# Transformer layer with attention and mixture of experts in raw Bass: how the first attention units' projections wait for PSUM banks 6 and 7

A Trainium2 kernel in raw Bass, reviewed for correctness before it was run.

## The reference

~~~python
import numpy as np
import jax
import jax.numpy as jnp
def _softmax(x, axis=-1):
    return jax.nn.softmax(x, axis=axis)
def _gelu(x):
    return jax.nn.gelu(x, approximate=True)
def _silu(x):
    return jax.nn.silu(x)
def _sigmoid(x):
    return jax.nn.sigmoid(x)
def _layernorm(x, axis=-1, eps=1e-05):
    m = jnp.mean(x, axis=axis, keepdims=True)
    v = jnp.var(x, axis=axis, keepdims=True)
    return (x - m) / jnp.sqrt(v + eps)
def _scatter_add(tgt, idx, src, axis=0):
    return tgt.at[idx].add(src)
def _segment_sum(src, seg, n):
    return jax.ops.segment_sum(src, seg, n)
kernel_name = 'mk_prb_d1_jaxref_r8_b47a8b'
def setup_inputs(seed: int=0):
    np.random.seed(seed)
    _w = jnp.asarray
    def _L0_attn_setup():
        import jax, jax.numpy as jnp
        import numpy as np
        B, T, D_MODEL = (4, 256, 256)
        NUM_HEADS, HEAD_SIZE = (16, 128)
        MODEL_SIZE = 256
        key = jax.random.key(seed)
        ks = jax.random.split(key, 9)
        s = 0.02 / np.sqrt(D_MODEL)
        so = 0.02 / np.sqrt(NUM_HEADS * HEAD_SIZE)
        return {'query': jax.random.normal(ks[0], (B, T, D_MODEL), jnp.float32), 'w_q': jax.random.normal(ks[1], (D_MODEL, NUM_HEADS * HEAD_SIZE), jnp.float32) * s, 'b_q': jnp.zeros((NUM_HEADS * HEAD_SIZE,), jnp.float32), 'w_k': jax.random.normal(ks[2], (D_MODEL, NUM_HEADS * HEAD_SIZE), jnp.float32) * s, 'b_k': jnp.zeros((NUM_HEADS * HEAD_SIZE,), jnp.float32), 'w_v': jax.random.normal(ks[3], (D_MODEL, NUM_HEADS * HEAD_SIZE), jnp.float32) * s, 'b_v': jnp.zeros((NUM_HEADS * HEAD_SIZE,), jnp.float32), 'w_o': jax.random.normal(ks[4], (NUM_HEADS * HEAD_SIZE, MODEL_SIZE), jnp.float32) * so, 'b_o': jnp.zeros((MODEL_SIZE,), jnp.float32)}
    _L0_attn_in = _L0_attn_setup()
    def _L0_ffn_setup():
        import jax, jax.numpy as jnp
        import numpy as np
        TOP_K = 4
        key = jax.random.key(seed)
        ks = jax.random.split(key, 8)
        B, S, H = (1, 128, 256)
        E, I = (60, 176)
        I_SH = 704
        s = 0.02
        return {'hidden_states': jax.random.normal(ks[0], (B, S, H), jnp.float32), 'gate_w': jax.random.normal(ks[1], (E, H), jnp.float32) * s, 'shared_gate_w': jax.random.normal(ks[2], (1, H), jnp.float32) * s, 'w13': jax.random.normal(ks[3], (E, 2 * I, H), jnp.float32) * s, 'w2': jax.random.normal(ks[4], (E, H, I), jnp.float32) * s, 'se_gate_up_w': jax.random.normal(ks[5], (2 * I_SH, H), jnp.float32) * s, 'se_down_w': jax.random.normal(ks[6], (H, I_SH), jnp.float32) * s}
    _L0_ffn_in = _L0_ffn_setup()
    _d = {'L0_attn_query': _L0_attn_in['query'], 'L0_attn_w_q': _L0_attn_in['w_q'], 'L0_attn_b_q': _L0_attn_in['b_q'], 'L0_attn_w_k': _L0_attn_in['w_k'], 'L0_attn_b_k': _L0_attn_in['b_k'], 'L0_attn_w_v': _L0_attn_in['w_v'], 'L0_attn_b_v': _L0_attn_in['b_v'], 'L0_attn_w_o': _L0_attn_in['w_o'], 'L0_attn_b_o': _L0_attn_in['b_o'], 'L0_ffn_gate_w': _L0_ffn_in['gate_w'], 'L0_ffn_shared_gate_w': _L0_ffn_in['shared_gate_w'], 'L0_ffn_w13': _L0_ffn_in['w13'], 'L0_ffn_w2': _L0_ffn_in['w2'], 'L0_ffn_se_gate_up_w': _L0_ffn_in['se_gate_up_w'], 'L0_ffn_se_down_w': _L0_ffn_in['se_down_w']}
    _x0 = _d['L0_attn_query']
    _d['L0_attn_query'] = jax.random.normal(jax.random.fold_in(jax.random.key(seed), 1), (2, 512, 256), dtype=_x0.dtype)
    del _x0
    return _d
def reference(L0_attn_query, L0_attn_w_q, L0_attn_b_q, L0_attn_w_k, L0_attn_b_k, L0_attn_w_v, L0_attn_b_v, L0_attn_w_o, L0_attn_b_o, L0_ffn_gate_w, L0_ffn_shared_gate_w, L0_ffn_w13, L0_ffn_w2, L0_ffn_se_gate_up_w, L0_ffn_se_down_w):
    def _L0_attn_ref(query, w_q, b_q, w_k, b_k, w_v, b_v, w_o, b_o):
        import jax, jax.numpy as jnp
        import numpy as np
        B, T, D_MODEL = (4, 256, 256)
        NUM_HEADS, HEAD_SIZE = (16, 128)
        MODEL_SIZE = 256
        B_, T_, _ = query.shape
        q = (query @ w_q + b_q).reshape(B_, T_, NUM_HEADS, HEAD_SIZE)
        k = (query @ w_k + b_k).reshape(B_, T_, NUM_HEADS, HEAD_SIZE)
        v = (query @ w_v + b_v).reshape(B_, T_, NUM_HEADS, HEAD_SIZE)
        logits = jnp.einsum('bthd,bThd->bhtT', q, k) * jax.lax.rsqrt(jnp.float32(HEAD_SIZE))
        i = jnp.arange(T_, dtype=jnp.int32)[:, None]
        j = jnp.arange(T_, dtype=jnp.int32)
        mask = (i >= j).astype(logits.dtype)
        logits = logits - 10000000000.0 * (1.0 - mask)
        weights = jax.nn.softmax(logits, axis=-1)
        attn = jnp.einsum('bhtT,bThd->bthd', weights, v).reshape(B_, T_, NUM_HEADS * HEAD_SIZE)
        out = attn @ w_o + b_o
        return out
    def _L0_ffn_ref(hidden_states, gate_w, shared_gate_w, w13, w2, se_gate_up_w, se_down_w):
        import jax, jax.numpy as jnp
        import numpy as np
        TOP_K = 4
        orig_shape = hidden_states.shape
        E, H = gate_w.shape
        I = w2.shape[2]
        x = hidden_states.reshape(-1, H)
        M = x.shape[0]
        gu = x @ se_gate_up_w.T
        I_sh = se_down_w.shape[1]
        shared = jax.nn.silu(gu[:, :I_sh]) * gu[:, I_sh:] @ se_down_w.T
        shared = shared * jax.nn.sigmoid(x @ shared_gate_w.T)
        logits = x @ gate_w.T
        probs = jax.nn.softmax(logits.astype(jnp.float32), axis=-1)
        weights, sel = jax.lax.top_k(probs, TOP_K)
        cw = jnp.zeros((M, E), jnp.float32).at[jnp.arange(M)[:, None], sel].add(weights)
        def step(acc, ews):
            w13_e, w2_e, cw_e = ews
            gu_e = x @ w13_e.T
            h = jax.nn.silu(gu_e[:, :I]) * gu_e[:, I:]
            return (acc + cw_e[:, None] * (h @ w2_e.T), None)
        sparse, _ = jax.lax.scan(step, jnp.zeros((M, H), jnp.float32), (w13, w2, cw.T))
        return (shared + sparse).reshape(orig_shape)
    x = L0_attn_query
    xn = _layernorm(x, axis=-1)
    x = x + _L0_attn_ref(xn, L0_attn_w_q, L0_attn_b_q, L0_attn_w_k, L0_attn_b_k, L0_attn_w_v, L0_attn_b_v, L0_attn_w_o, L0_attn_b_o) + _L0_ffn_ref(xn, L0_ffn_gate_w, L0_ffn_shared_gate_w, L0_ffn_w13, L0_ffn_w2, L0_ffn_se_gate_up_w, L0_ffn_se_down_w)
    return x
_drawn_inputs = setup_inputs
def setup_inputs(seed=0):
    import zlib
    import numpy as np
    out = dict(_drawn_inputs(seed))
    spreads = {'L0_attn_b_q': (0.0, 2.0),
     'L0_attn_b_k': (0.0, 2.0),
     'L0_attn_b_v': (0.0, 2.0),
     'L0_attn_b_o': (0.0, 0.42)}
    factors = {'L0_attn_w_q': 200.0,
     'L0_attn_w_k': 187.139,
     'L0_attn_w_v': 189.397,
     'L0_attn_w_o': 8.0,
     'L0_ffn_gate_w': 8.0,
     'L0_ffn_shared_gate_w': 8.0,
     'L0_ffn_w13': 8.0,
     'L0_ffn_w2': 8.0,
     'L0_ffn_se_gate_up_w': 4.03,
     'L0_ffn_se_down_w': 4.037}
    for name, (base, spread) in spreads.items():
        noise = np.random.default_rng([zlib.crc32(name.encode()), seed]).standard_normal(out[name].shape)
        drawn = base * np.exp(spread * noise) if base else spread * noise
        out[name] = jnp.asarray(drawn.astype(out[name].dtype))
    for name, factor in factors.items():
        out[name] = (out[name] * factor).astype(out[name].dtype)
    return out
~~~

## The kernel before

This version failed with a data race:

~~~text
PsumBankConflict: PSUM bank conflict (core 0): PE WRITE(bank6) and the earlier DVE READ(bank6) both use PSUM bank 6, partitions 0-31, and nothing orders them: the earlier instruction is DVE instruction #420 and engine PE is only synchronized with DVE instructions through #418. Two engines may not access one 2048-byte PSUM bank within the same 32-partition quadrant at the same time, reads included and whether or not their bytes overlap (here partitions 0-127 on DVE and 0-127 on PE): the bank is one single-ported RAM per partition and the hardware does not arbitrate. On trn2 the NEFF runs to completion and NRT reports TRAINIUM_NC_ERROR_TYPE_PSUM_COLLISION (NRT_EXEC_COMPLETED_WITH_ERR, code 1004), a colliding read can return corrupted data and a colliding Activation or DVE write is mostly dropped; measured for every pairing of a PE write, an Activation read or write and a DVE read or write in one block, clean across quadrants and across banks. Order the two with a semaphore wait, or put them on different banks. (neuron-cc's scheduler fences such pairs, in a pass concourse does not run; Tile serializes the accesses to each PSUM bank.)
Prior Instruction I-3272 : DVE TensorTensor out=[dt.float32@v_sb_set+256:[[2048, 128], [1, 256]]] in=[dt.float32@bank6_set+256:[[512, 128], [1, 256]], dt.float32@bv_sb_set:[[2048, 128], [1, 256]]] op=AluOpType.add  update:S[a_vs]++1
[cut]
~~~

~~~python
from contextlib import ExitStack
import concourse.bass as bass
from concourse import mybir
F32 = mybir.dt.float32
BF16 = mybir.dt.bfloat16
I32 = mybir.dt.int32
U32 = mybir.dt.uint32
ALU = mybir.AluOpType
ACT = mybir.ActivationFunctionType
AX = mybir.AxisListType
P = 128
BATCH, SEQ, D = 2, 512, 256
TOK = BATCH * SEQ
TT = TOK // P
QT = SEQ // P
HC = D // P
NH, HD = 16, 128
UNITS = BATCH * NH
E, TOPK, I = 60, 4, 176
IH = I // 2
SHARED = 4
SCALE = float(HD) ** -0.5
MASKED = -1e10
EPS = 1e-5
TILES = (TOK * TOPK + E * (P - 1)) // P
RING = 4
ROUND = 1.5 * 2 ** 23
P_AT = {0: 0, 2: 128, 1: 512, 3: 768}
PT_AT = {0: 0, 1: 512, 3: 896, 2: 1024}
PCOLS = 1280
def wait(eng, sem, value):
    if isinstance(value, int) and value <= 0:
        return
    eng.wait_ge(sem, value)
def layer_kernel(nc, x, w_qk, w_v, w_o, b_v, b_o, gates, w_up, w_down, out):
    with ExitStack() as ctx:
        def sb(name, shape, dt=F32):
            return ctx.enter_context(nc.sbuf_tensor(name, shape, dt))
        def sem(name):
            return ctx.enter_context(nc.semaphore(name))
        x_slots = nc.dram_tensor("x_slots", [TILES * P, D], F32)
        y_slots = nc.dram_tensor("y_slots", [TILES * P, D], F32)
        banks = [ctx.enter_context(nc.psum_tensor(f"bank{k}", [P, 512], F32)) for k in range(8)]
        ident = sb("ident", [P, P])
        identb = sb("identb", [P, P], BF16)
        maskb = sb("maskb", [P, P], BF16)
        earlier = sb("earlier", [P, P], BF16)
        upto = sb("upto", [P, P], BF16)
        onesb = sb("onesb", [P, P], BF16)
        iota_e = sb("iota_e", [P, E])
        iota_p = sb("iota_p", [P, 1])
        zeros = sb("zeros", [P, TILES * D // 8])
        x_sb = sb("x_sb", [P, TT, D])
        xn = sb("xn", [P, TT, D])
        xnT = sb("xnT", [P, HC, TOK])
        acc = sb("acc", [P, TT, D])
        moe = sb("moe", [P, TT, D])
        bo_sb = sb("bo_sb", [P, D])
        bv_sb = sb("bv_sb", [P, NH * HD])
        stats = sb("stats", [P, TT, 6])
        mv = sb("mv", [P, TT, 2])
        rstd = sb("rstd", [P, TT])
        vareps = sb("vareps", [P, TT])
        root = sb("root", [P, TT])
        gates_sb = sb("gates_sb", [P, HC, E + 1])
        lmax = sb("lmax", [P, TT])
        shifted = sb("shifted", [P, TT, E])
        probs = sb("probs", [P, TT, E])
        psum_e = sb("psum_e", [P, TT])
        top = sb("top", [P, TT, 8])
        topi = sb("topi", [P, TT, 8], U32)
        topf = sb("topf", [P, TT, 8])
        onehot = sb("onehot", [P, TOPK, TT, E])
        pair = sb("pair", [P, 2, TT, E])
        chosen = sb("chosen", [P, TT, E], BF16)
        ntile = sb("ntile", [E, P])
        ntileb = sb("ntileb", [E, P], BF16)
        ends = sb("ends", [P, E])
        base = sb("base", [P, E])
        place = sb("place", [P, TT, E])
        slotf = sb("slotf", [P, TOPK, TT])
        slot = sb("slot", [P, TOPK, TT], I32)
        owner = sb("owner", [P, 1])
        ownerb = sb("ownerb", [P, 1], BF16)
        owners = sb("owners", [1, P], I32)
        sgate = sb("sgate", [P, TT])
        wup_sh = sb("wup_sh", [P, SHARED, HC * 2 * I])
        wdn_sh = sb("wdn_sh", [IH, SHARED, 2 * D])
        x_t = sb("x_t", [P, RING, D])
        wup = sb("wup", [P, RING, HC * 2 * I])
        wdn = sb("wdn", [IH, RING, 2 * D])
        xT = sb("xT", [P, 2, HC * P])
        sil = sb("sil", [P, 2, I])
        hid = sb("hid", [P, 2, I])
        hT = sb("hT", [IH, 2, 2 * P])
        y_sb = sb("y_sb", [P, RING, D])
        got = sb("got", [P, 4, D])
        part = sb("part", [P, D])
        wqk_sb = sb("wqk_sb", [P, 2, 2 * HC * HD + 2])
        wv_sb = sb("wv_sb", [P, HC * 2 * HD])
        wo_sb = sb("wo_sb", [P, 2, D])
        qT = sb("qT", [P, SEQ])
        kT = sb("kT", [P, SEQ])
        v_sb = sb("v_sb", [P, 2, QT, 2 * HD])
        prob = sb("prob", [P, PCOLS])
        probT = sb("probT", [P, PCOLS])
        oT = sb("oT", [P, SEQ])
        nmax = sb("nmax", [P, 2, QT])
        sums = sb("sums", [P, 2, QT])
        rsum = sb("rsum", [P, 2, QT])
        ld_x, ld_gates, ld_bias, ld_shared = sem("ld_x"), sem("ld_gates"), sem("ld_bias"), sem("ld_shared")
        zeroed, scattered, out_st = sem("zeroed"), sem("scattered"), sem("out_st")
        ld_tile = [sem(f"ld_tile{k}") for k in range(RING)]
        y_st = [sem(f"y_st{k}") for k in range(RING)]
        fetched = [sem(f"fetched{k}") for k in range(4)]
        ld_qk = [sem(f"ld_qk{k}") for k in range(2)]
        ld_o = [sem(f"ld_o{k}") for k in range(2)]
        ld_v = sem("ld_v")
        const0, const1, const2 = sem("const0"), sem("const1"), sem("const2")
        dve_chain, xn_rdy = sem("dve_chain"), sem("xn_rdy")
        var_rdy, root_rdy = sem("var_rdy"), sem("root_rdy")
        xnT_ps, xnT_rdy, acc_init = sem("xnT_ps"), sem("xnT_rdy"), sem("acc_init")
        gate_ps, sg_exp = sem("gate_ps"), sem("sg_exp")
        rt_shift, rt_exp, rt_chosen, rt_ntile, rt_owner = (
            sem("rt_" + n) for n in ("shift", "exp", "chosen", "ntile", "owner"))
        count_ps, start_ps, owner_ps = sem("count_ps"), sem("start_ps"), sem("owner_ps")
        slots_rdy, owners_rdy, sgate_rdy = sem("slots_rdy"), sem("owners_rdy"), sem("sgate_rdy")
        s_h, s_sil, s_hid, s_hTp, s_hT, s_y, s_acc = (
            sem("s_" + n) for n in ("h", "sil", "hid", "hTp", "hT", "y", "acc"))
        e_xTp, e_xT, e_h, e_sil, e_hid, e_hTp, e_hT, e_y, e_yc = (
            sem("e_" + n) for n in ("xTp", "xT", "h", "sil", "hid", "hTp", "hT", "y", "yc"))
        scaled, summed = sem("scaled"), sem("summed")
        a_q, a_k, a_v, a_qs, a_ks, a_vs = (sem("a_" + n) for n in ("q", "k", "v", "qs", "ks", "vs"))
        a_s, a_max, a_exp, a_tp, a_pt, a_ptd, a_pv, a_ot = (
            sem("a_" + n) for n in ("s", "max", "exp", "tp", "pt", "ptd", "pv", "ot"))
        a_rs, a_out, a_acc = sem("a_rs"), sem("a_out"), sem("a_acc")
        total = sem("total")
        block = ctx.enter_context(nc.Block())
        @block.sync
        def _(sp):
            sp.dma_start(x_sb[:, :, :], x.rearrange("(t p) d -> p t d", p=P)).then_inc(ld_x, 16)
            sp.dma_start(gates_sb[:, :, :], gates).then_inc(ld_gates, 16)
            sp.dma_start(bo_sb[:, :], b_o.to_broadcast([P, D])).then_inc(ld_bias, 16)
            sp.dma_start(bv_sb[:, :], b_v.to_broadcast([P, NH * HD])).then_inc(ld_bias, 16)
            sp.dma_start(wup_sh[:, :, :], w_up[E:E + SHARED].rearrange("s p n -> p s n")).then_inc(ld_shared, 16)
            sp.dma_start(wdn_sh[:, :, :], w_down[E:E + SHARED].rearrange("s p n -> p s n")).then_inc(ld_shared, 16)
            wait(sp, owners_rdy, 1)
            wait(sp, scattered, 16 * TOPK * TT)
            def load_tile(i, k):
                wait(sp, e_xTp, i - RING + 1)
                wait(sp, e_h, i - RING + 1)
                wait(sp, e_y, i - RING + 1)
                e = sp.value_load(owners[0:1, bass.ds(i, 1)], min_val=0, max_val=E - 1)
                sp.dma_start(x_t[:, k, :], x_slots[bass.ds(i * P, P), :]).then_inc(ld_tile[k], 16)
                sp.dma_start(wup[:, k, :], w_up[bass.ds(e, 1)].rearrange("s p n -> p (s n)")).then_inc(ld_tile[k], 16)
                sp.dma_start(wdn[:, k, :], w_down[bass.ds(e, 1)].rearrange("s p n -> p (s n)")).then_inc(ld_tile[k], 16)
            for i in range(RING):
                load_tile(i, i)
            with sp.Fori(1, TILES // RING) as n:
                for k in range(RING):
                    load_tile(n * RING + k, k)
            for i in range(TILES // RING * RING, TILES):
                load_tile(i, i % RING)
            def load_pair(n):
                for h in range(2):
                    wait(sp, a_k, 4 * n - 1 + h)
                    sp.dma_start(wqk_sb[:, h, :], w_qk[bass.ds(2 * n + h, 1)].rearrange("s p n -> p (s n)")).then_inc(ld_qk[h], 16)
                    if h == 0:
                        wait(sp, a_v, 4 * n)
                        sp.dma_start(wv_sb[:, :], w_v[bass.ds(n, 1)].rearrange("s p n -> p (s n)")).then_inc(ld_v, 16)
                for h in range(2):
                    wait(sp, a_out, 2 * (4 * n - 1 + h))
                    sp.dma_start(wo_sb[:, h, :], w_o[bass.ds(2 * n + h, 1)].rearrange("s p n -> p (s n)")).then_inc(ld_o[h], 16)
            load_pair(0)
            with sp.Fori(1, NH // 2) as n:
                load_pair(n)
            for t in range(TT):
                wait(sp, total, t + 1)
                sp.dma_start(out[t * P:(t + 1) * P, :], acc[:, t, :]).then_inc(out_st, 16)
            wait(sp, out_st, 16 * TT)
        def combine(pool, n):
            t, j = divmod(n, TOPK)
            weight = top[:, t, j:j + 1]
            sums_before = (TOPK - 1) * t + max(j - 1, 0)
            wait(pool, fetched[n % 4], 16 * (n // 4 + 1))
            wait(pool, summed, sums_before)
            into = moe[:, t, :] if j == 0 else part[:, :]
            pool.tensor_scalar(into, got[:, n % 4, :], weight, None, ALU.mult).then_inc(scaled, 1)
            if j:
                wait(pool, scaled, n + 1)
                pool.tensor_tensor(moe[:, t, :], moe[:, t, :], part[:, :], ALU.add).then_inc(summed, 1)
        @block.gpsimd
        def _(pool):
            pool.memset(zeros[:, :], 0.0).then_inc(const0, 1)
            pool.memset(ident[:, :], 0.0).then_inc(const1, 1)
            pool.memset(identb[:, :], 0.0).then_inc(const1, 1)
            pool.memset(maskb[:, :], 0.0).then_inc(const1, 1)
            pool.memset(earlier[:, :], 1.0).then_inc(const1, 1)
            pool.memset(upto[:, :], 1.0).then_inc(const1, 1)
            pool.memset(onesb[:, :], 1.0).then_inc(const1, 1)
            wait(pool, const1, 6)
            for m in (ident, identb):
                pool.affine_select(out=m[:, :], in_=m[:, :], compare_op=ALU.not_equal, fill=1.0,
                                   base=0, pattern=[[-1, P]], channel_multiplier=1).then_inc(const2, 1)
            pool.affine_select(out=maskb[:, :], in_=maskb[:, :], compare_op=ALU.is_ge, fill=MASKED / SCALE,
                               base=0, pattern=[[-1, P]], channel_multiplier=1).then_inc(const2, 1)
            pool.affine_select(out=earlier[:, :], in_=earlier[:, :], compare_op=ALU.is_ge, fill=0.0,
                               base=-1, pattern=[[1, P]], channel_multiplier=-1).then_inc(const2, 1)
            pool.affine_select(out=upto[:, :], in_=upto[:, :], compare_op=ALU.is_ge, fill=0.0,
                               base=0, pattern=[[1, P]], channel_multiplier=-1).then_inc(const2, 1)
            pool.iota(iota_e[:, :], pattern=[[1, E]], base=0, channel_multiplier=0, allow_small_or_imprecise_dtypes=True).then_inc(const2, 1)
            pool.iota(iota_p[:, :], pattern=[[1, 1]], base=0, channel_multiplier=1, allow_small_or_imprecise_dtypes=True).then_inc(const2, 1)
            wait(pool, zeroed, 16 * 8)
            wait(pool, slots_rdy, 1)
            for t in range(TT):
                for j in range(TOPK):
                    pool.indirect_dma_start(
                        out=x_slots[:, :], out_offset=bass.IndirectOffsetOnAxis(ap=slot[:, j, t:t + 1], axis=0),
                        in_=xn[:, t, :], in_offset=None).then_inc(scattered, 16)
            for k in range(RING):
                wait(pool, y_st[k], 16 * ((TILES - 1 - k) // RING + 1))
            n = 0
            for t in range(TT):
                for j in range(TOPK):
                    wait(pool, scaled, n - 3)
                    pool.indirect_dma_start(
                        out=got[:, n % 4, :], out_offset=None, in_=y_slots[:, :],
                        in_offset=bass.IndirectOffsetOnAxis(ap=slot[:, j, t:t + 1], axis=0)).then_inc(fetched[n % 4], 16)
                    if n >= 2:
                        combine(pool, n - 2)
                    n += 1
            for m in (n - 2, n - 1):
                combine(pool, m)
        @block.tensor
        def _(pe):
            wait(pe, const2, 7)
            for n in range(2 * HC):
                c, g = n % HC, n // HC
                for m in range(4):
                    t = 4 * g + m
                    wait(pe, xn_rdy, t + 1)
                    ins = pe.transpose(banks[n][:, m * P:(m + 1) * P], xn[:, t, c * P:(c + 1) * P], ident[:, :])
                ins.then_inc(xnT_ps, 1)
            wait(pe, xnT_rdy, 4)
            wait(pe, ld_gates, 16)
            for t in range(TT):
                for c in range(HC):
                    ins = pe.matmul(banks[4][:, t * 64:t * 64 + E + 1], xnT[:, c, t * P:(t + 1) * P],
                                    gates_sb[:, c, :], start=c == 0, stop=c == HC - 1)
            ins.then_inc(gate_ps, 1)
            wait(pe, rt_chosen, 1)
            for t in range(TT):
                for s in range(t + 1):
                    pe.matmul(banks[5][:, t * E:(t + 1) * E], (earlier if s == t else onesb)[:, :],
                              chosen[:, s, :], start=s == 0, stop=s == t)
            for t in range(TT):
                ins = pe.matmul(banks[6][0:E, 0:P], chosen[:, t, :], onesb[:, :], start=t == 0, stop=t == TT - 1)
            ins.then_inc(count_ps, 1)
            wait(pe, rt_ntile, 1)
            pe.matmul(banks[7][:, 0:E], ntileb[:, :], earlier[0:E, 0:E], start=True, stop=True)
            pe.matmul(banks[7][:, 64:64 + E], ntileb[:, :], upto[0:E, 0:E], start=True, stop=True).then_inc(start_ps, 1)
            wait(pe, rt_owner, 1)
            pe.matmul(banks[6][0:1, 0:P], ownerb[:, :], identb[:, :], start=True, stop=True).then_inc(owner_ps, 1)
            wait(pe, ld_shared, 32)
            last = SHARED * TT - 1
            def s_step(k, q, t):
                up = not isinstance(k, int) or k < last
                if up:
                    q1, t1 = (q + 1, 0) if t == TT - 1 else (q, t + 1)
                    wait(pe, s_sil, k)
                    wait(pe, s_hid, k)
                    for c in range(HC):
                        ins = pe.matmul(banks[t1 % 2][:, 0:2 * I], xnT[:, c, t1 * P:(t1 + 1) * P],
                                        wup_sh[:, bass.ds(q1, 1), c * 2 * I:(c + 1) * 2 * I].rearrange("p a n -> p (a n)"),
                                        start=c == 0, stop=c == HC - 1)
                    ins.then_inc(s_h, 1)
                if not isinstance(k, int) or 0 <= k <= last:
                    wait(pe, s_hid, k + 1)
                    wait(pe, s_hT, k - 1)
                    for c in range(2):
                        ins = pe.transpose(banks[2 + t % 2][0:IH, c * P:(c + 1) * P],
                                           hid[:, t % 2, c * IH:(c + 1) * IH], ident[:, :])
                    ins.then_inc(s_hTp, 1)
                if not isinstance(k, int) or k >= 1:
                    q0, t0 = (q - 1, TT - 1) if t == 0 else (q, t - 1)
                    wait(pe, s_hT, k)
                    wait(pe, s_acc, k - 2)
                    for c in range(2):
                        ins = pe.matmul(banks[6 + t0 % 2][:, 0:D], hT[:, t0 % 2, c * P:(c + 1) * P],
                                        wdn_sh[:, bass.ds(q0, 1), c * D:(c + 1) * D].rearrange("p a n -> p (a n)"),
                                        start=c == 0, stop=c == 1)
                    ins.then_inc(s_y, 1)
            wait(pe, owners_rdy, 1)
            wait(pe, sgate_rdy, 1)
            run_shared(pe, s_step)
            wait(pe, s_acc, last + 1)
            def e_step(i, j):
                static = isinstance(i, int)
                if not static or 0 <= i + 1 < TILES:
                    k, b = (j + 1) % RING, (j + 1) % 2
                    wait(pe, e_xT, i + 2)
                    wait(pe, e_sil, i)
                    wait(pe, e_hid, i)
                    for c in range(HC):
                        ins = pe.matmul(banks[b][:, 0:2 * I], xT[:, b, c * P:(c + 1) * P],
                                        wup[:, k, c * 2 * I:(c + 1) * 2 * I], start=c == 0, stop=c == HC - 1)
                    ins.then_inc(e_h, 1)
                if not static or 0 <= i < TILES:
                    wait(pe, e_hid, i + 1)
                    wait(pe, e_hT, i - 1)
                    for c in range(2):
                        ins = pe.transpose(banks[2 + j % 2][0:IH, c * P:(c + 1) * P],
                                           hid[:, j % 2, c * IH:(c + 1) * IH], ident[:, :])
                    ins.then_inc(e_hTp, 1)
                if not static or 0 <= i + 2 < TILES:
                    k, b = (j + 2) % RING, j % 2
                    if static:
                        wait(pe, ld_tile[k], 48 * ((i + 2) // RING + 1))
                    else:
                        wait(pe, ld_tile[k], 48 * (1 + (j + 2) // RING) + (i - j) * (48 // RING))
                    wait(pe, e_xT, i + 1)
                    for c in range(HC):
                        ins = pe.transpose(banks[4 + b][:, c * P:(c + 1) * P], x_t[:, k, c * P:(c + 1) * P], ident[:, :])
                    ins.then_inc(e_xTp, 1)
                if not static or 0 <= i - 1 < TILES:
                    k, b = (j - 1) % RING, (j - 1) % 2
                    wait(pe, e_hT, i)
                    wait(pe, e_yc, i - 2)
                    for c in range(2):
                        ins = pe.matmul(banks[6 + b][:, 0:D], hT[:, b, c * P:(c + 1) * P],
                                        wdn[:, k, c * D:(c + 1) * D], start=c == 0, stop=c == 1)
                    ins.then_inc(e_y, 1)
            run_tiles(pe, e_step)
            wait(pe, e_yc, TILES)
            def project(u, j, n):
                h, b = j % 2, j // 2
                wait(pe, ld_qk[h], 16 * n + 16)
                for which, done in ((0, a_q), (1, a_k)):
                    wait(pe, a_acc, 2 * (u - 3) + 1 + which)
                    for c in range(HC):
                        at = (which * HC + c) * HD
                        ins = pe.matmul(banks[6 + which][:, :], wqk_sb[:, h, at:at + HD],
                                        xnT[:, c, b * SEQ:(b + 1) * SEQ], start=c == 0, stop=c == HC - 1)
                    ins.then_inc(done, 1)
                if h == 0:
                    wait(pe, ld_v, 16 * n + 16)
                    for g in range(2):
                        wait(pe, (a_qs, a_ks)[g], u + 1)
                        for m in range(2):
                            t = b * QT + 2 * g + m
                            for c in range(HC):
                                ins = pe.matmul(banks[6 + g][:, m * 2 * HD:(m + 1) * 2 * HD],
                                                xnT[:, c, t * P:(t + 1) * P],
                                                wv_sb[:, c * 2 * HD:(c + 1) * 2 * HD], start=c == 0, stop=c == HC - 1)
                        ins.then_inc(a_v, 1)
            def scores(u):
                wait(pe, a_qs, u + 1)
                wait(pe, a_ks, u + 1)
                wait(pe, a_exp, 3 * u)
                wait(pe, a_pt, 2 * u)
                for q, bank, at in ((0, 0, 0), (2, 0, P), (1, 1, 0), (3, 2, 0)):
                    keys = (q + 1) * P
                    pe.matmul(banks[bank][:, at:at + keys], qT[:, q * P:(q + 1) * P], kT[:, 0:keys],
                              start=True, stop=False)
                    ins = pe.matmul(banks[bank][:, at + q * P:at + keys], identb[:, :], maskb[:, :],
                                    start=False, stop=True)
                    if q:
                        ins.then_inc(a_s, 1)
            def transposes(u):
                wait(pe, a_exp, 3 * u + 3)
                wait(pe, a_pt, 2 * u)
                wait(pe, a_ptd, u)
                for bank, at, keys in ((3, 0, (0,)), (4, 0, (1, 3)), (1, 2 * P, (2,))):
                    for k in keys:
                        for q in range(k, QT):
                            ins = pe.transpose(banks[bank][:, at:at + P],
                                               prob[:, P_AT[q] + k * P:P_AT[q] + (k + 1) * P], ident[:, :])
                            at += P
                    ins.then_inc(a_tp, 1)
            def output(u, j, n):
                h = j % 2
                wait(pe, a_ot, u + 1)
                wait(pe, ld_o[h], 16 * n + 16)
                for g in range(2):
                    if isinstance(u, int) and u + 2 >= UNITS:
                        wait(pe, a_acc, 2 * u - 1 + g)
                    elif h == 0:
                        wait(pe, a_vs, u + 3 + g)
                    else:
                        wait(pe, (a_qs, a_ks)[g], u + 3)
                    for m in range(2):
                        q = 2 * g + m
                        ins = pe.matmul(banks[6 + g][:, m * D:(m + 1) * D], oT[:, q * P:(q + 1) * P],
                                        wo_sb[:, h, :], start=True, stop=True)
                    ins.then_inc(a_out, 1)
            def weigh(u, j):
                h, b = j % 2, j // 2
                wait(pe, a_pt, 2 * u + 2)
                wait(pe, a_ptd, u + 1)
                wait(pe, a_vs, u + 2 - h)
                wait(pe, a_ot, u)
                for k in range(QT):
                    ins = pe.matmul(banks[5][:, k * P:SEQ], v_sb[:, b, k, h * HD:(h + 1) * HD],
                                    probT[:, PT_AT[k]:PT_AT[k] + SEQ - k * P], start=k == 0, stop=k == QT - 1)
                ins.then_inc(a_pv, 1)
            def a_step(u, j, n):
                if exists(u + 1, UNITS):
                    project(u + 1, (j + 1) % 4, n + (j == 3))
                if exists(u, UNITS):
                    transposes(u)
                if exists(u - 1, UNITS):
                    output(u - 1, (j - 1) % 4, n - (j == 0))
                if exists(u + 1, UNITS):
                    scores(u + 1)
                if exists(u, UNITS):
                    weigh(u, j)
            run_units(pe, a_step)
        @block.scalar
        def _(act):
            wait(act, const0, 1)
            flat = x_slots.rearrange("(p r) d -> p (r d)", p=P)
            width = TILES * D // 8
            for k in range(8):
                act.dma_start(flat[:, k * width:(k + 1) * width], zeros[:, :]).then_inc(zeroed, 16)
            wait(act, var_rdy, 1)
            act.activation(root[:, :], vareps[:, :], ACT.Sqrt).then_inc(root_rdy, 1)
            for n in range(2 * HC):
                c, g = n % HC, n // HC
                wait(act, xnT_ps, n + 1)
                act.activation(xnT[:, c, g * 4 * P:(g + 1) * 4 * P], banks[n][:, :], ACT.Copy).then_inc(xnT_rdy, 1)
            wait(act, rt_shift, 1)
            act.activation(probs[:, :, :], shifted[:, :, :], ACT.Exp).then_inc(rt_exp, 1)
            logits = banks[4][:, :].rearrange("p (t e) -> p t e", e=64)
            act.activation(sgate[:, :], logits[:, :, E:E + 1].rearrange("p t a -> p (t a)"), ACT.Exp,
                           scale=-1.0).then_inc(sg_exp, 1)
            def s_step(k, t):
                if exists(k + 1, SHARED * TT):
                    b = (t + 1) % 2
                    wait(act, s_h, k + 2)
                    wait(act, s_hid, k)
                    act.activation(sil[:, b, :], banks[b][:, 0:I], ACT.Silu).then_inc(s_sil, 1)
                if exists(k, SHARED * TT):
                    b = t % 2
                    wait(act, s_hTp, k + 1)
                    wait(act, s_y, k - 1)
                    act.activation(hT[:, b, :], banks[2 + b][0:IH, 0:2 * P], ACT.Copy).then_inc(s_hT, 1)
            run_shared(act, lambda k, q, t: s_step(k, t))
            def e_step(i, j):
                if exists(i + 1, TILES):
                    b = (j + 1) % 2
                    wait(act, e_h, i + 2)
                    wait(act, e_hid, i)
                    act.activation(sil[:, b, :], banks[b][:, 0:I], ACT.Silu).then_inc(e_sil, 1)
                if exists(i, TILES):
                    b = j % 2
                    wait(act, e_hTp, i + 1)
                    wait(act, e_y, i - 1)
                    act.activation(hT[:, b, :], banks[2 + b][0:IH, 0:2 * P], ACT.Copy).then_inc(e_hT, 1)
                if exists(i - 2, TILES):
                    k = (j - 2) % RING
                    wait(act, e_yc, i - 1)
                    act.dma_start(y_slots[bass.ds((i - 2) * P, P), :], y_sb[:, k, :]).then_inc(y_st[k], 16)
            run_tiles(act, e_step)
            def a_step(u, j, n):
                if exists(u + 1, UNITS):
                    h = (j + 1) % 2
                    wait(act, a_k, u + 2)
                    wait(act, a_s, 3 * (u + 1))
                    act.activation(kT[:, :], banks[7][:, :], ACT.Identity,
                                   bias=wqk_sb[:, h, 4 * HD + 1:4 * HD + 2]).then_inc(a_ks, 1)
                if exists(u, UNITS):
                    wait(act, a_tp, 3 * u + 1)
                    wait(act, a_pv, u)
                    act.activation(probT[:, 0:SEQ], banks[3][:, :], ACT.Copy).then_inc(a_pt, 1)
                    wait(act, a_tp, 3 * u + 3)
                    act.activation(probT[:, 2 * SEQ:PCOLS], banks[1][:, 2 * P:SEQ], ACT.Copy).then_inc(a_pt, 1)
                if exists(u + 1, UNITS):
                    b = (j + 1) % 2
                    wait(act, a_tp, 3 * (u + 1))
                    for q, bank, at in ((0, 0, 0), (2, 0, P), (1, 1, 0), (3, 2, 0)):
                        wait(act, a_max, 3 * (u + 1) + 1 + bank)
                        keys = (q + 1) * P
                        ins = act.activation(prob[:, P_AT[q]:P_AT[q] + keys], banks[bank][:, at:at + keys], ACT.Exp,
                                             bias=nmax[:, b, q:q + 1], accum_out=sums[:, b, q:q + 1])
                        if q:
                            ins.then_inc(a_exp, 1)
                if exists(u, UNITS):
                    wait(act, a_pv, u + 1)
                    wait(act, a_out, 2 * u)
                    act.activation(oT[:, :], banks[5][:, :], ACT.Copy).then_inc(a_ot, 1)
            run_units(act, a_step)
        @block.vector
        def _(dve):
            chain = [0]
            def link(ins):
                chain[0] += 1
                ins.then_inc(dve_chain, 1)
                wait(dve, dve_chain, chain[0])
            wait(dve, ld_x, 16)
            for t in range(TT):
                ins = dve.bn_stats(stats[:, t, :], x_sb[:, t, :])
            link(ins)
            for t in range(TT):
                ins = dve.bn_aggr(mv[:, t, :], stats[:, t, :])
            link(ins)
            dve.tensor_scalar(vareps[:, :], mv[:, :, 1], EPS, None, ALU.add).then_inc(var_rdy, 1)
            wait(dve, root_rdy, 1)
            link(dve.reciprocal(rstd[:, :], root[:, :]))
            link(dve.tensor_tensor(root[:, :], rstd[:, :], rstd[:, :], ALU.mult))
            link(dve.tensor_tensor(root[:, :], root[:, :], vareps[:, :], ALU.mult))
            link(dve.tensor_scalar(root[:, :], root[:, :], -0.5, 1.5, ALU.mult, ALU.add))
            link(dve.tensor_tensor(rstd[:, :], rstd[:, :], root[:, :], ALU.mult))
            for t in range(TT):
                dve.tensor_scalar(xn[:, t, :], x_sb[:, t, :], mv[:, t, 0:1], rstd[:, t:t + 1],
                                  ALU.subtract, ALU.mult).then_inc(xn_rdy, 1)
            wait(dve, ld_bias, 32)
            dve.tensor_tensor(acc[:, :, :], x_sb[:, :, :], bo_sb[:, None, :].to_broadcast([P, TT, D]),
                              ALU.add).then_inc(acc_init, 1)
            logits = banks[4][:, :].rearrange("p (t e) -> p t e", e=64)[:, :, 0:E]
            over = [P, TT, E]
            wait(dve, gate_ps, 1)
            wait(dve, const2, 7)
            link(dve.tensor_reduce(lmax[:, :], logits, AX.X, ALU.max))
            dve.tensor_tensor(shifted[:, :, :], logits, lmax[:, :, None].to_broadcast(over), ALU.subtract).then_inc(rt_shift, 1)
            wait(dve, rt_exp, 1)
            link(dve.tensor_reduce(psum_e[:, :], probs[:, :, :], AX.X, ALU.add))
            link(dve.reciprocal(psum_e[:, :], psum_e[:, :]))
            link(dve.tensor_tensor(probs[:, :, :], probs[:, :, :], psum_e[:, :, None].to_broadcast(over), ALU.mult))
            for t in range(TT):
                ins = dve.max(top[:, t, :], probs[:, t, :])
            link(ins)
            for t in range(TT):
                ins = dve.max_index(topi[:, t, :], top[:, t, :], probs[:, t, :])
            link(ins)
            link(dve.tensor_copy(topf[:, :, :], topi[:, :, :]))
            for j in range(TOPK):
                ins = dve.tensor_tensor(onehot[:, j], iota_e[:, None, :].to_broadcast(over),
                                        topf[:, :, j:j + 1].to_broadcast(over), ALU.is_equal)
            link(ins)
            for j in range(2):
                ins = dve.tensor_tensor(pair[:, j], onehot[:, 2 * j], onehot[:, 2 * j + 1], ALU.add)
            link(ins)
            dve.tensor_tensor(chosen[:, :, :], pair[:, 0], pair[:, 1], ALU.add).then_inc(rt_chosen, 1)
            wait(dve, count_ps, 1)
            link(dve.tensor_scalar(ntile[:, :], banks[6][0:E, 0:P], float(P - 1), 1.0 / P, ALU.add, ALU.mult))
            link(dve.tensor_scalar(ntile[:, :], ntile[:, :], -(P - 1) / (2.0 * P), ROUND, ALU.add, ALU.add))
            dve.tensor_scalar(ntileb[:, :], ntile[:, :], ROUND, None, ALU.subtract).then_inc(rt_ntile, 1)
            wait(dve, start_ps, 1)
            link(dve.tensor_scalar(ends[:, :], banks[7][:, 64:64 + E], iota_p[:, 0:1], None, ALU.is_le))
            link(dve.tensor_reduce(owner[:, :], ends[:, :], AX.X, ALU.add))
            dve.tensor_scalar(ownerb[:, :], owner[:, :], float(E - 1), None, ALU.min).then_inc(rt_owner, 1)
            link(dve.tensor_scalar(base[:, :], banks[7][:, 0:E], float(P), None, ALU.mult))
            link(dve.tensor_tensor(place[:, :, :], banks[5][:, 0:TT * E].rearrange("p (t e) -> p t e", e=E),
                                   base[:, None, :].to_broadcast(over), ALU.add))
            for j in range(TOPK):
                link(dve.tensor_tensor(pair[:, j % 2], onehot[:, j], place[:, :, :], ALU.mult))
                link(dve.tensor_reduce(slotf[:, j, :], pair[:, j % 2], AX.X, ALU.add))
            dve.tensor_copy(slot[:, :, :], slotf[:, :, :]).then_inc(slots_rdy, 1)
            wait(dve, owner_ps, 1)
            dve.tensor_copy(owners[:, :], banks[6][0:1, 0:P]).then_inc(owners_rdy, 1)
            wait(dve, sg_exp, 1)
            link(dve.tensor_scalar(sgate[:, :], sgate[:, :], 1.0, None, ALU.add))
            dve.reciprocal(sgate[:, :], sgate[:, :]).then_inc(sgate_rdy, 1)
            wait(dve, sgate_rdy, 1)
            wait(dve, acc_init, 1)
            def s_step(k, t):
                if exists(k + 1, SHARED * TT):
                    b = (t + 1) % 2
                    wait(dve, s_sil, k + 2)
                    wait(dve, s_hTp, k)
                    dve.tensor_tensor(hid[:, b, :], sil[:, b, :], banks[b][:, I:2 * I], ALU.mult).then_inc(s_hid, 1)
                if exists(k - 1, SHARED * TT):
                    b, t0 = (t - 1) % 2, (t - 1) % TT
                    wait(dve, s_y, k)
                    wait(dve, s_acc, k - TT)
                    dve.scalar_tensor_tensor(out=acc[:, t0, :], in0=banks[6 + b][:, 0:D], scalar=sgate[:, t0:t0 + 1],
                                             in1=acc[:, t0, :], op0=ALU.mult, op1=ALU.add).then_inc(s_acc, 1)
            run_shared(dve, lambda k, q, t: s_step(k, t))
            def e_step(i, j):
                if exists(i + 1, TILES):
                    b = (j + 1) % 2
                    wait(dve, e_sil, i + 2)
                    wait(dve, e_hTp, i)
                    dve.tensor_tensor(hid[:, b, :], sil[:, b, :], banks[b][:, I:2 * I], ALU.mult).then_inc(e_hid, 1)
                if exists(i + 2, TILES):
                    b = j % 2
                    wait(dve, e_xTp, i + 3)
                    wait(dve, e_h, i + 1)
                    dve.tensor_copy(xT[:, b, :], banks[4 + b][:, 0:HC * P]).then_inc(e_xT, 1)
                if exists(i - 1, TILES):
                    b, k = (j - 1) % 2, (j - 1) % RING
                    wait(dve, e_y, i)
                    if isinstance(i, int):
                        wait(dve, y_st[k], 16 * ((i - 1) // RING))
                    else:
                        wait(dve, y_st[k], (i - j) * (16 // RING) - (16 if j == 0 else 0))
                    dve.tensor_copy(y_sb[:, k, :], banks[6 + b][:, 0:D]).then_inc(e_yc, 1)
            run_tiles(dve, e_step)
            def a_step(u, j, n):
                if exists(u + 1, UNITS):
                    j1, n1 = (j + 1) % 4, n + (j == 3)
                    h, b = j1 % 2, j1 // 2
                    wait(dve, a_q, u + 2)
                    wait(dve, a_s, 3 * (u + 1))
                    dve.tensor_scalar(qT[:, :], banks[6][:, :], wqk_sb[:, h, 4 * HD:4 * HD + 1], SCALE,
                                      ALU.add, ALU.mult).then_inc(a_qs, 1)
                    if h == 0:
                        wait(dve, a_pv, u - 1)
                        bias = bv_sb[:, bass.ds(n1 * 2 * HD, 2 * HD)]
                        for g in range(2):
                            wait(dve, a_v, u + 2 + g)
                            for m in range(2):
                                ins = dve.tensor_tensor(v_sb[:, b, 2 * g + m, :], banks[6 + g][:, m * 2 * HD:(m + 1) * 2 * HD],
                                                        bias, ALU.add)
                            ins.then_inc(a_vs, 1)
                if exists(u, UNITS):
                    wait(dve, a_tp, 3 * u + 2)
                    wait(dve, a_pv, u)
                    dve.tensor_copy(probT[:, SEQ:2 * SEQ], banks[4][:, :]).then_inc(a_ptd, 1)
                    wait(dve, a_exp, 3 * u + 3)
                    dve.reciprocal(rsum[:, j % 2, :], sums[:, j % 2, :]).then_inc(a_rs, 1)
                if exists(u - 1, UNITS):
                    j0 = (j - 1) % 4
                    wait(dve, a_rs, u)
                    wait(dve, a_acc, 2 * (u - 1))
                    for g in range(2):
                        wait(dve, a_out, 2 * (u - 1) + 1 + g)
                        for m in range(2):
                            q = 2 * g + m
                            to = acc[:, (j0 // 2) * QT + q, :]
                            ins = dve.scalar_tensor_tensor(out=to, in0=banks[6 + g][:, m * D:(m + 1) * D],
                                                           scalar=rsum[:, j0 % 2, q:q + 1], in1=to,
                                                           op0=ALU.mult, op1=ALU.add)
                        ins.then_inc(a_acc, 1)
                if exists(u + 1, UNITS):
                    b = (j + 1) % 2
                    for q, bank, at in ((0, 0, 0), (2, 0, P), (1, 1, 0), (3, 2, 0)):
                        wait(dve, a_s, 3 * (u + 1) + 1 + bank)
                        ins = dve.tensor_reduce(nmax[:, b, q:q + 1], banks[bank][:, at:at + (q + 1) * P],
                                                AX.X, ALU.max, negate=True)
                        if q:
                            ins.then_inc(a_max, 1)
            run_units(dve, a_step)
            wait(dve, summed, (TOPK - 1) * TT)
            wait(dve, a_acc, 2 * UNITS)
            for t in range(TT):
                dve.tensor_tensor(acc[:, t, :], acc[:, t, :], moe[:, t, :], ALU.add).then_inc(total, 1)
def exists(index, count):
    return not isinstance(index, int) or 0 <= index < count
def run_shared(eng, step):
    step(-1, -1, TT - 1)
    for t in range(TT):
        step(t, 0, t)
    with eng.Fori(1, SHARED - 1) as q:
        for t in range(TT):
            step(q * TT + t, q, t)
    for t in range(TT):
        step((SHARED - 1) * TT + t, SHARED - 1, t)
    step(SHARED * TT, SHARED, 0)
def run_tiles(eng, step):
    full = (TILES - 2) // RING
    for i in range(-2, RING):
        step(i, i % RING)
    with eng.Fori(1, full) as n:
        for j in range(RING):
            step(n * RING + j, j)
    for i in range(full * RING, TILES + 2):
        step(i, i % RING)
def run_units(eng, step):
    for u in range(-1, 4):
        step(u, u % 4, u // 4)
    with eng.Fori(1, UNITS // 4 - 1) as n:
        for j in range(4):
            step(n * 4 + j, j, n)
    for u in range(UNITS - 4, UNITS + 1):
        step(u, u % 4, u // 4)
def kernel(L0_attn_query, L0_attn_w_q, L0_attn_b_q, L0_attn_w_k, L0_attn_b_k, L0_attn_w_v, L0_attn_b_v,
           L0_attn_w_o, L0_attn_b_o, L0_ffn_gate_w, L0_ffn_shared_gate_w, L0_ffn_w13, L0_ffn_w2,
           L0_ffn_se_gate_up_w, L0_ffn_se_down_w):
    import numpy as np
    import concourse.bacc as bacc
    from concourse.bass_utils import run_bass_kernel_spmd
    f = np.ascontiguousarray
    def by_head(w):
        return np.asarray(w).reshape(HC, P, NH, HD).transpose(2, 1, 0, 3)
    def column(b):
        return np.asarray(b).reshape(NH, HD, 1)
    w_qk = f(np.concatenate([by_head(L0_attn_w_q).reshape(NH, P, HC * HD), by_head(L0_attn_w_k).reshape(NH, P, HC * HD),
                             column(L0_attn_b_q), column(L0_attn_b_k)], axis=2))
    w_v = f(np.asarray(L0_attn_w_v).reshape(HC, P, NH // 2, 2 * HD).transpose(2, 1, 0, 3).reshape(NH // 2, P, HC * 2 * HD))
    w_o = f(np.asarray(L0_attn_w_o).reshape(NH, HD, D))
    gate_up = np.asarray(L0_ffn_se_gate_up_w).reshape(2, SHARED, I, D).transpose(1, 0, 2, 3).reshape(SHARED, 2 * I, D)
    down = np.asarray(L0_ffn_se_down_w).reshape(D, SHARED, I).transpose(1, 0, 2)
    up_all = np.concatenate([np.asarray(L0_ffn_w13), gate_up])
    down_all = np.concatenate([np.asarray(L0_ffn_w2), down])
    w_up = f(up_all.transpose(0, 2, 1).reshape(E + SHARED, HC, P, 2 * I).transpose(0, 2, 1, 3).reshape(E + SHARED, P, HC * 2 * I))
    w_down = f(down_all.transpose(0, 2, 1).reshape(E + SHARED, 2, IH, D).transpose(0, 2, 1, 3).reshape(E + SHARED, IH, 2 * D))
    gates = f(np.concatenate([np.asarray(L0_ffn_gate_w), np.asarray(L0_ffn_shared_gate_w)]).T.reshape(HC, P, E + 1).transpose(1, 0, 2))
    arrays = {
        "x": f(np.asarray(L0_attn_query).reshape(TOK, D)), "w_qk": w_qk, "w_v": w_v, "w_o": w_o,
        "b_v": f(np.asarray(L0_attn_b_v).reshape(1, NH * HD)), "b_o": f(np.asarray(L0_attn_b_o).reshape(1, D)),
        "gates": gates, "w_up": w_up, "w_down": w_down,
    }
    nc = bacc.Bacc("TRN2", target_bir_lowering=False, num_devices=1)
    args = [nc.dram_tensor(name, a.shape, mybir.dt.from_np(a.dtype), kind="ExternalInput").ap() for name, a in arrays.items()]
    out = nc.dram_tensor("out", (TOK, D), F32, kind="ExternalOutput").ap()
    layer_kernel(nc, *args, out)
    r = run_bass_kernel_spmd(nc, [arrays], core_ids=[0])
    return r.results[0]["out"].reshape(BATCH, SEQ, D)
~~~

## The change

The kernel computes one layer: layernorm, causal attention over 16 heads and two batches, a top-4 mixture of 60 experts and a shared expert, all added to the input. Every engine runs its own pipelined program, with hand-written semaphores between them. The change gives `project` explicit waits for the first units. Unit 1 waits until the value rows of unit 0 have left banks 6 and 7, unit 2 waits until unit 1's q and k have been copied out, and later units keep the wait on the output accumulation that last used the banks.

~~~diff
--- before.py
+++ after.py
@@ -335,9 +335,14 @@
             def project(u, j, n):
                 h, b = j % 2, j // 2
                 wait(pe, ld_qk[h], 16 * n + 16)
                 for which, done in ((0, a_q), (1, a_k)):
-                    wait(pe, a_acc, 2 * (u - 3) + 1 + which)
+                    if isinstance(u, int) and u == 1:
+                        wait(pe, a_vs, 1 + which)
+                    elif isinstance(u, int) and u == 2:
+                        wait(pe, (a_qs, a_ks)[which], 2)
+                    else:
+                        wait(pe, a_acc, 2 * (u - 3) + 1 + which)
                     for c in range(HC):
                         at = (which * HC + c) * HD
                         ins = pe.matmul(banks[6 + which][:, :], wqk_sb[:, h, at:at + HD],
                                         xnT[:, c, b * SEQ:(b + 1) * SEQ], start=c == 0, stop=c == HC - 1)
~~~

## The check

The check is the build for the chip, then a run in the instruction-level simulator with its race detector on. The run must end, and the outputs must be finite and agree with the reference within bounds. The ways it can end:

A. it passes
B. a data race: two accesses to the same memory (SBUF, PSUM or DRAM) that nothing orders, a PSUM bank conflict among them
C. a semaphore race: a wait that different increments can meet, or an increment or clear that is not ordered with a wait and can change what the wait sees
D. deadlock or hang: instructions wait on each other for ever, whether the build finds the cycle, the simulator stops, or the run times out
E. NaN or inf turns up in an output or on the way
F. wrong values: finite, but they differ from the reference by more than the check allows
G. a read of memory that was never written or still holds another tile's data, or an access out of bounds
H. the build refuses the kernel: no space, an operand or instruction that the hardware rules do not allow, or a check of the builder such as low-precision accumulation
I. the chip stops the program with an error

## The review, before the run

**Banks 6 and 7, the changed area.** The Trainium skill's PSUM page says that two engines may not touch one bank and quadrant together, reads included. The last user before each q/k projection is therefore what matters.
- `project(0)` follows `wait(pe, e_yc, TILES)`. Safe.
- `project(1)` follows unit 0's v. DVE raises `a_vs` to 1 after bank 6 and to 2 after bank 7, and `wait(pe, a_vs, 1 + which)` matches. This closes the reported conflict.
- `project(2)` follows unit 1's q and k. `scores(1)` already waited for `a_qs` and `a_ks` at 2, so the new wait is redundant and harmless.
- `project(u)` for u ≥ 3 follows `output(u-3)`, which leaves `a_acc` at 2(u-3)+1 and 2(u-3)+2. The `else` branch matches, in the loop as well.
- `output(w)` follows `project(w+2)`. For even w, `a_vs` is w+3+g; for odd w, `a_qs` and `a_ks` are w+3. The tail waits `2 * u - 1 + g`, which is 59/60 and 61/62. Safe.

**Deadlock.** The `a_vs` increments come from DVE step -1, before that step's maxima. They depend only on `project(0)`, so the new wait adds no cycle. The remaining steps wait only on work that is earlier in program order.

**Other banks.**
- Banks 0 to 2: `scores` waits for `a_exp` 3u and `a_pt` 2u. The DVE maxima are covered through `a_max` and then `a_exp`.
- Bank 1's upper half is written only after `a_exp` 3u+3.
- Banks 3 and 4 are guarded by `a_pt` and `a_ptd`, and bank 5 by `a_ot`.

**On-chip buffers.**
- `qT` and `kT` are rewritten after `a_s` 3(u+1).
- `prob` is rewritten after `a_tp`, and `probT` after `a_pv`.
- `v_sb[:, b]` is rewritten after `a_pv` u-1, which covers both units that last read that half.
- `oT` is rewritten after `a_out` 2u.
- `sums`, `nmax` and `rsum` alternate by parity and are ordered through `a_max`, `a_s` and `a_exp`.
- In the Pool combine, `got`, `part` and `moe` are covered by `fetched`, `scaled` and `summed`.

**Weight reloads, the place that deserves least trust.** `load_pair` guards `wqk_sb[:, h, :]` with `wait(sp, a_k, 4 * n - 1 + h)`. That proves that PE has finished the k matmul of unit 4n-2+h, but PE is not the slot's only reader. The tile has 2·HC·HD+2 = 514 columns, and columns 512 and 513 hold the q and k biases.
- DVE reads `wqk_sb[:, h, 4 * HD:4 * HD + 1]` when it forms `qT`, after `a_q`.
- ACT reads `bias=wqk_sb[:, h, 4 * HD + 1:4 * HD + 2]` when it forms `kT`, after `a_k`.

Take n=1, h=0. SP issues the DMA over all 514 columns of slot 0 once `a_k` reaches 3, the count left by unit 2's k matmul. ACT's `kT` for unit 2 also waits for `a_k` 3, so the same increment releases the overwriting DMA and the reader. DVE's `qT` for unit 2 waits only for `a_q` 3 and `a_s` 6.

SP waits on neither `a_qs` nor `a_ks`, and no indirect path supplies them. PE's unit 2 projection waited for `a_qs` and `a_ks` at 2, which covers unit 1. For n=1 the earlier `a_out` waits in `load_pair(0)` are zero or negative and are skipped. The same hole occurs for h=1 and for every later pair.

DMA latency probably lets the reads win in time, so the numbers may be right. The two accesses are still unordered, which is what the detector reports. The earlier run stopped at `project(1)`, before this reload.

`wv_sb` and `wo_sb` have PE as their only reader, and `a_v` 4n and `a_out` 2(4n-1+h) cover them.

**Layouts and numerics.** `P_AT` and `PT_AT` agree with the transposes. The mask goes in through an accumulating matmul, and every row keeps its diagonal. Scaling by `rsum` after the output projection is valid row by row. No NaN source or unwritten read was found.

Chances: A 0.12, B 0.80, C 0.02, D 0.02, E 0.01, F 0.02, G 0.01, H 0.00, I 0.00.

Forecast: B

## The result

The version failed with a data race.

~~~text
RaceCondition: Single-core race (core 0)
WRITE(wqk_sb) without proper synchronization with prior op READ(wqk_sb) which is DVE instruction #434, but this WRITE is only synchronized with DVE instructions through #428. The current op is SDMA packets on HWDGE queue of SP (qSPDynamicHW) engines 0,1,2,3,4,5,6,7,8,9,10,11,12,13,14,15 (#284 on engine 0).
Prior Instruction I-3305 : DVE TensorScalarPtr wait:S[a_s]>=6 out=[dt.float32@qT_set:[[512, 128], [1, 512]]] in=[dt.float32@bank6_set:[[512, 128], [1, 512]], dt.float32@wqk_sb_set+512:[[1028, 128], [1, 1]], 0.08838834764831845] op0=AluOpType.add reverse0=False op1=AluOpType.mult reverse1=False apply_transpose=False is_tensor_scalar_addr=False is_scalar_tensor_tensor=False is_tensor_tensor_scan=False negate_second_output=False  update:S[a_qs]++1
Current Instruction I-383 :  SP DMACopy out=[dt.float32@wqk_sb_set:[[1028, 128], [1, 514]], R64[SP_bcreg0_lo:SP_bcreg0_hi]] in=[dt.float32@w_qk_set:R[SP_tmp_381][[514, 128], [1, 514]], R64[SP_bcreg0_lo:SP_bcreg0_hi]] queue=qSPDynamicHW mode=Copy oob_is_err=True cce_op=AluOpType.bypass single_packet=False ant_dge_precooked=True  update:S[ld_qk0]+=16
~~~

## The repair

A later version passed the same check. Against the failing version:

~~~diff
--- before.py
+++ after.py
@@ -163,7 +163,8 @@
                 load_tile(i, i % RING)
             def load_pair(n):
                 for h in range(2):
-                    wait(sp, a_k, 4 * n - 1 + h)
+                    wait(sp, a_qs, 4 * n - 1 + h)
+                    wait(sp, a_ks, 4 * n - 1 + h)
                     sp.dma_start(wqk_sb[:, h, :], w_qk[bass.ds(2 * n + h, 1)].rearrange("s p n -> p (s n)")).then_inc(ld_qk[h], 16)
                     if h == 0:
                         wait(sp, a_v, 4 * n)
~~~

## Why

**The fault.** SP's `load_pair` reuses a weight slot too early:

`wait(sp, a_k, 4 * n - 1 + h)`
`sp.dma_start(wqk_sb[:, h, :], ...)`

`a_k` is raised by PE's k matmul. It shows that PE has finished with the slot, but PE is only one of three readers. The slot has 2·HC·HD+2 = 514 columns. Column 512 is the q bias, which DVE reads as `wqk_sb[:, h, 4 * HD:4 * HD + 1]`. Column 513 is the k bias, which ACT reads as `bias=wqk_sb[:, h, 4 * HD + 1:4 * HD + 2]`.

**Matching the message.**
- The current op writes 514 columns at the start of `wqk_sb` and updates `ld_qk0`, so it is a load of slot h=0. Its source address is in a register, so it is a load in the `Fori`.
- The prior op is the `qT` instruction. It reads `wqk_sb_set+512` and waits for `S[a_s]>=6`.
- DVE waits `3 * (u + 1)` on `a_s`, so u = 1 and the instruction forms `qT` for unit 2. Unit 2 is the last user of slot 0 before pair n=1 overwrites it.
- For n=1, h=0 SP waits for `a_k` 3, the count left by `project(2)`. DVE's `qT` for unit 2 is released separately, by `a_q` 3 and `a_s` 6. Nothing places one before the other.

**Where #428 comes from.** The earlier message puts the second `v_sb` add of unit 0 at DVE #420, with PE known through #418, the `qT` of unit 0. Counting on, with waits not counted:
- #421 and #422 are the other two adds, and #423 to #426 are unit 0's maxima.
- #427 is `qT` of unit 1, #428 is the `probT` copy of unit 0, #429 is the reciprocal, and #430 to #433 are unit 1's maxima.
- #434 is `qT` of unit 2.

Before `project(2)`, PE ran `weigh(0)`, which waits for `a_ptd` 1, the increment of #428. The wait for `a_qs` 2 in `project(2)` reaches only #427. When `a_k` 3 arrives, SP therefore knows DVE through #428, as printed.

**What the change did.** `load_pair` is the same before and after. The new waits in `project` dealt with the bank 6 conflict, and this run reports a later DVE instruction instead. The reload hole was already there and became the first failure. The repair leaves `project` alone.

**The repair.** SP now waits for `a_qs` and `a_ks`, each at `4 * n - 1 + h`. Units 0 to 4n-2+h give exactly that many increments, and unit 4n-2+h is the last user of slot h in pair n-1.
- `a_qs` is raised by the DVE instruction that reads column 512.
- `a_ks` is raised by the ACT instruction that reads column 513. ACT waited for `a_k` at the same count, so `a_ks` also covers PE's k matmul and the q matmul ahead of it. This is why `a_k` could be dropped.

Both lines are needed by this reasoning. `a_ks` alone says nothing of DVE's read, and `a_qs` alone covers the q matmul but not the k matmul or ACT. Neither line was run alone. The repair is a cure, since the DMA now waits for its readers' own completion. The version with only this difference passed.

**Not settled.** The tool named only the DVE read. Whether ACT's read would have been reported on its own, and what values the failing order would have given, is not run.

## On a chip

It could do harm: if the DMA overtook DVE, some partitions of `qT` for unit 2 (head 0, batch 1) would get head 2's bias, which gives finite wrong values and no error. The code shows that nothing orders the two, and the Trainium skill's architecture overview calls unsynchronised concurrent access to one memory a real hazard. How often the DMA would win depends on timing that nothing shown measures.

## The review in hindsight

The review was right, down to the trip and the slot. The deciding step was to list every reader of `wqk_sb` rather than only the matmuls: "PE has finished the k matmul of unit 4n-2+h, but PE is not the slot's only reader." It then tied columns 512 and 513 to DVE and ACT and worked n=1, h=0 with numbers: `a_k` 3 releases the DMA, while DVE's read waits for `a_q` 3 and `a_s` 6. The message shows this pair of instructions.

It also looked for an indirect path and found that PE's knowledge ended at unit 1. The precise bound is one DVE instruction later, through `a_ptd` in `weigh(0)`, which does not alter the outcome.

One remark had no support: "DMA latency probably lets the reads win in time". No durations were worked out, and DVE has a reciprocal and four maxima queued ahead of that read. The forecast did not rest on it.

## What to carry to other kernels

Before a DMA refills a buffer, list every engine that reads any column of it, biases packed beside weights included, and wait on each reader's own completion count or on a count that also covers it. A semaphore raised by the producer of a reader's other input releases the refill and the reader together and orders nothing between them. When a repair removes the first reported race, go on to check the reuse waits further down the program, since each run shown here reported a single fault and the second one stood behind the first.
